# A change to a kernel

A Trainium2 kernel in Tile. Each change is traced through the code before it is run; then its result is given, and at the end why.

## The inputs

From the reference program:

~~~python
kernel_name = 'mk_gnn_ffn_d2_gnn_r32_03c08d'
~~~

The reference program's inputs, by name, type and shape:

~~~text
x: float32 [3125, 256]
src: int32 [50000]
dst: int32 [50000]
L0_gnn_weight: float32 [256, 256]
L0_gnn_bias: float32 [256]
L0_ffn_gamma: float32 [256]
L0_ffn_beta: float32 [256]
L0_ffn_Wr: float32 [256, 8]
L0_ffn_br: float32 [8]
L0_ffn_W1: float32 [8, 256, 512]
L0_ffn_b1: float32 [8, 512]
L0_ffn_W2: float32 [8, 512, 256]
L0_ffn_b2: float32 [8, 256]
L1_gnn_W1: float32 [256, 256]
L1_gnn_b1: float32 [256]
L1_gnn_W2: float32 [256, 256]
L1_gnn_b2: float32 [256]
L1_gnn_W3: float32 [256, 256]
L1_gnn_b3: float32 [256]
L1_ffn_router_w: float32 [32, 256]
L1_ffn_router_b: float32 [32]
L1_ffn_W1: float32 [32, 256, 64]
L1_ffn_b1: float32 [32, 64]
L1_ffn_W2: float32 [32, 64, 256]
L1_ffn_b2: float32 [32, 256]
~~~

## The kernel

This version passes the check below. Parts that the changes do not touch are left out, as marked.

~~~python
import heapq
import math
from contextlib import ExitStack
from types import SimpleNamespace
import concourse.bass as bass
import concourse.tile as tile
from concourse import mybir
from concourse._compat import with_exitstack
F32 = mybir.dt.float32
F32R = mybir.dt.float32r
F16 = mybir.dt.float16
BF16 = mybir.dt.bfloat16
I32 = mybir.dt.int32
U32 = mybir.dt.uint32
AF = mybir.ActivationFunctionType
OP = mybir.AluOpType
AX = mybir.AxisListType
PSUM = bass.MemoryType.PSUM
DRAM = bass.MemoryType.DRAM
N = 3125
D = 256
E = 50000
NB = 25
NP = 3128
WD = 20
EPS = 1e-5
CH = [256] * 12 + [56]
CW = 256
ND = (8, 7, 7, 7)
NDA = max(ND)
DEV = 5
def ends(e):
    u = min(max(e / E, 0), 1)
    return N * u * u, 2 * N * u * math.sqrt(u * (1 - u) / E)
def at_column(c):
    u = math.sqrt(c / N)
    return E * u, math.sqrt(E * u * (1 - u))
def sparse_tiles():
    m, d = at_column(256 * min(ND))
    n = math.ceil((E - m + DEV * d + 160) / 128)
    t = []
    for i in range(n):
        (c0, d0), (c1, d1) = (ends(E - 128 * (n - k)) for k in (i, i + 1))
        lo = math.floor(c0 - DEV * d0) - 1
        t.append((lo, min(math.ceil(c1 + DEV * d1) + 2, NP) - lo))
    for i in range(0, n, TB):
        w = max(x[1] for x in t[i:i + TB])
        t[i:i + TB] = [(min(lo, NP - w), w) for lo, _ in t[i:i + TB]]
    return t
TB = 4
NGB = 12
SP = sparse_tiles()
NS = len(SP)
ES = E - 128 * NS
NO = next(t for t in range(NS) if SP[t][0] >= 256 * NDA)
EA = ES + 128 * NO
def edge_groups():
    def width(e, k):
        s = N * ((min(e + k, E) / E) ** 2 - (e / E) ** 2)
        return math.ceil(s + 4 * s / math.sqrt(k)) + 1
# ... lines 61 to 71 left out
GR = edge_groups()
NG = len(GR)
GE = 20
GS = next(g for g in range(NG) if GR[g][1] == 1)
KA = 2
ORDER = []
# ... lines 78 to 83 left out
POS = {t: i for i, (g, t) in enumerate(ORDER)}
GORD = [g for g, t in ORDER if t == GR[g][0] + GR[g][1] - 1]
NA = len(ORDER)
ET = NA + NS - NO
ETP = -(-ET // GE) * GE
ETX = ETP + NO
FC = 256 * NDA + 112
ZC = FC + WD
BC = ZC + 2 * D
CS = BC + TB * 59
E0, H0, PG0, P0 = 8, 512, 256, 32
E1, H1, PG1, P1 = 32, 64, 128, 56
L0, L1 = 28, 40
RW = 260
SPARE = 3200
XR = SPARE + 256
W1C = 2 * H0 + 4
W2C = 4 * D
ZK = 2048.0
@with_exitstack
def gnn_moe_kernel(ctx: ExitStack, tc: tile.TileContext, io, dbg=None):
    nc = tc.nc
    dbg = dbg or {}
    V, S, G, T = nc.vector, nc.scalar, nc.gpsimd, nc.tensor
    ctx.enter_context(tc.manual_schedule())
    big = ctx.enter_context(tc.tile_pool(name="big", bufs=1))
    cst = ctx.enter_context(tc.tile_pool(name="cst", bufs=1))
    dr = ctx.enter_context(tc.tile_pool(name="dr", bufs=1, space=DRAM))
    AP_ = big.tile([128, NB, WD + NP], F16, name="A")
    A = AP_[:, :, WD:]
    X1 = dr.tile([XR, D], F32, name="X1")
    ZS = [dr.tile([NB, 128, 2 * D], F16, name=f"ZS{i}") for i in range(2)]
    R0 = dr.tile([P0 * PG0, RW], F32, name="R0")
    SPR = dr.tile([128, RW], F32, name="SPR")
    R1 = dr.tile([P1 * PG1, RW], F32, name="R1")
    W1S = dr.tile([E0, 128, W1C], F32, name="W1S")
    W2S = dr.tile([E0, 128, W2C], F32, name="W2S")
    def zslot(k):
        return A[:, k, ZC:ZC + 2 * D].rearrange("p (t d) -> p t d", t=2)
    def xslot(k):
        return xl_ if k == NB - 1 else zslot(k + 1).rearrange("p a b -> p (a b)").bitcast(F32)
    def rows_of(j):
        return 128 if j < NB - 1 else NP - 128 * (NB - 1)
    def valid_of(j):
        return 128 if j < NB - 1 else N - 128 * (NB - 1)
    few = cst.tile([128, 16], F32, name="few")
    mdeg, ih, iy, sh, half, pf, one32, mh_ = (few[:, i:i + 1] for i in range(8))
    wg = few[:, 8:10]
    ioh = cst.tile([128, 128], F16, name="ioh")
    with tc.tile_pool(name="tmp", bufs=1) as tmp:
        it = tmp.tile([128, 128], I32, name="it")
        G.iota(it, pattern=[[1, 128]], base=0, channel_multiplier=0)
        V.tensor_copy(ioh, it)
        pi = tmp.tile([128, 1], I32, name="pi")
        G.iota(pi, pattern=[[0, 1]], base=0, channel_multiplier=1)
        V.tensor_copy(pf, pi)
    ident = cst.tile([128, 128], F32, name="ident")
    V.tensor_scalar(ident, ioh[:, :128], pf, None, op0=OP.is_equal)
    ident16 = cst.tile([128, 128], F16, name="ident16")
    V.tensor_copy(ident16, ident)
    tri = cst.tile([128, 128], F16, name="tri")
    V.tensor_scalar(tri, ioh[:, :128], pf, None, op0=OP.is_gt)
    badi = cst.tile([1, 4], I32, name="badi")
    xl_ = cst.tile([128, D], F32, name="xlast")
    mv0 = cst.tile([128, NB, 2], F32, name="mv0")
    c16 = cst.tile([128, 2], F16, name="c16")
# ... lines 150 to 153 left out
    spacer = cst.tile([1, 1], F32, name="spacer")
    V.memset(mh_, -0.5)
    mhalf = mh_.to_broadcast([128, NB])
    ids = cst.tile([128, NB], I32, name="ids")
    G.iota(ids, pattern=[[128, NB]], base=0, channel_multiplier=1)
    gam = cst.tile([128, 4], F32, name="gam")
    wr = cst.tile([128, 2, E0], F32, name="wr")
    rw = cst.tile([128, 2, E1], F32, name="rw")
    brb = cst.tile([128, E0], F32, name="brb")
    rbb = cst.tile([128, E1], F32, name="rbb")
    deg = cst.tile([128, NB], F32, name="deg")
    post = cst.tile([128, NB], F32, name="post")
    dinv = cst.tile([128, NB], F32, name="dinv")
    G.memset(half, 0.5)
    st0 = {}
    sc = cst.tile([128, 48], F32, name="sc")
    sci = cst.tile([128, 8], I32, name="sci")
    nsc = [0]
    def scalar_col():
        nsc[0] += 1
        return sc[:, nsc[0] - 1:nsc[0]]
    def pow2(bound):
        s, si = scalar_col(), scalar_col()
        t = sci[:, 0:4]
        V.tensor_scalar(t[:, 0:1], bound.bitcast(I32), 23, None, op0=OP.logical_shift_right)
        V.tensor_scalar(t[:, 1:2], t[:, 0:1], 20.0, -1.0, op0=OP.max, op1=OP.mult)
        V.tensor_scalar(t[:, 2:3], t[:, 1:2], 268.0, None, op0=OP.add)
        V.tensor_scalar(s.bitcast(I32), t[:, 2:3], 23, None, op0=OP.logical_shift_left)
        V.tensor_scalar(t[:, 3:4], t[:, 2:3], -1.0, 254.0, op0=OP.mult, op1=OP.add)
        V.tensor_scalar(si.bitcast(I32), t[:, 3:4], 23, None, op0=OP.logical_shift_left)
        return s, si
    def all_max(col, ps, name="psm"):
        p = ps.tile([128, 512], F32, name=name)[:, :128]
        T.transpose(p, col.to_broadcast([128, 128]), ident)
        r = scalar_col()
        V.tensor_reduce(r, p, axis=AX.X, op=OP.max)
        return r
    def abs_max(r, ap):
        V.tensor_reduce(r, ap, axis=AX.X, op=OP.max, apply_absolute_value=True)
    steps, cur, seq = [0.0], [0.0], [0]
    todo = []
    def later(n, f, *a):
        seq[0] += 1
        heapq.heappush(todo, (cur[0] + n, seq[0], f, a))
    def advance(g):
        for dt in g:
            later(dt, advance, g)
            return
    def spawn(n, f, *a):
        later(n, lambda: advance(f(*a)))
    def tick(n=1.0):
        steps[0] += n
        while todo and todo[0][0] <= steps[0]:
            t, _, f, a = heapq.heappop(todo)
            cur[0] = t
            f(*a)
        cur[0] = steps[0]
    def drain():
        while todo:
            tick(max(todo[0][0] - steps[0], 0.01))
    LA = 7
    with tc.tile_pool(name="ab", bufs=1) as ab, \
         tc.tile_pool(name="aw", bufs=LA + 3) as aw, \
         tc.tile_pool(name="ah", bufs=10) as ahp, \
         tc.tile_pool(name="wp", bufs=2) as wp, \
         tc.tile_pool(name="aps", bufs=2, space=PSUM) as aps, \
         tc.tile_pool(name="aps1", bufs=1, space=PSUM) as aps1:
        key = ab.tile([128, ETX], F32, name="key")
        sT = key.bitcast(I32)
        nc.sync.dma_start(sT, io["srcT"])
        t2 = ab.tile([128, ETX], F32, name="t2")
        nc.scalar.dma_start(t2.bitcast(I32), io["dstT"])
        eo = ab.tile([128, ETX], F32, name="eo")
        nc.sync.dma_start(eo.bitcast(I32), io["eo"].to_broadcast([128, ETX]))
        ep = ab.tile([128, ETX], F32, name="ep")
        nc.scalar.dma_start(ep.bitcast(I32), io["ep"].to_broadcast([128, ETX]))
        wdt = ab.tile([128, ETX], F16, name="wdt")
        nc.sync.dma_start(wdt, io["wdt"].to_broadcast([128, ETX]))
        t = wp.tile([128, 512], F32, name="w")
# ... lines 233 to 239 left out
        iok = ab.tile([128, NB * WD], F16, name="iok")
        iot = ab.tile([128, 128, TB], F16, name="iot")
        V.tensor_copy(iot, ioh[:, :, None].to_broadcast([128, 128, TB]))
        it = wp.tile([128, 512], F32, name="w").bitcast(I32)[:, :NB * WD]
        G.iota(it, pattern=[[1, NB * WD]], base=0, channel_multiplier=0)
        V.tensor_copy(iok, it)
        zer = ab.tile([128, WD], F16, name="zer")
        V.memset(zer, 0.0)
        t1 = ab.tile([128, ETX], F32, name="t1")
        slo = ab.tile([128, ETX], F16, name="slo")
        khi = ab.tile([128, 2, ETX], F16, name="khi")
        kp, shi = khi[:, 0], khi[:, 1]
        dst = ab.tile([128, ETX], F32, name="dst")
        sti = ab.tile([1, ETX], I32, name="sti")
# ... lines 254 to 280 left out
        def bad():
            m = ab.tile([128, 8], F32, name="bad")
# ... lines 283 to 306 left out
        ini = ab.tile([128, RW], F32, name="ini")
        G.memset(ini, 0.0)
        G.iota(ini[:, RW - 1:RW].bitcast(I32), pattern=[[0, 1]], base=SPARE, channel_multiplier=1)
        ini1 = ab.tile([128, RW], F32, name="ini1")
# ... lines 311 to 316 left out
        def spare(i):
            q = P0 // 4
            G.dma_start(R0.rearrange("(g s p) c -> s p g c", p=128, s=2)[i % 2, :, i // 2 * q:(i // 2 + 1) * q],
                        (ini, ini1)[i % 2][:, None, :RW].to_broadcast([128, q, RW]))
        for i in range(8):
            later(2 + 5 * i, spare, i)
        def stats(k):
            b = ab.tile([128, 6], F32, name="bnx")
            V.bn_stats(b, xslot(k))
            V.bn_aggr(mv0[:, k], b)
        OH, BH, DH, RH = {}, {}, {}, {}
        RB = 4
        def regs(eng, i, n):
            return nc.values_load_multi_w_load_instructions(
                sti[0:1, i:i + n], engines=(eng.engine,), min_val=0, max_val=FC + WD - min(g[4] for g in GR),
                skip_runtime_bounds_check_because="columns are held below FC")[1]
        def window(v, g):
            return AP_[:, :, bass.ds(v, GR[g][4])]
        def hots(b):
            lo, n = b * TB, min(TB, ET - b * TB)
            o = ahp.tile([128, 128, TB], F16, name="o")
            V.tensor_tensor(o[:, :, :n], iot[:, :, :n], slo[:, None, lo:lo + n].to_broadcast([128, 128, n]), op=OP.is_equal)
            d = ahp.tile([128, 2, NB, TB], F16, name="d")
            q = 0 if lo < NA else 1
            V.tensor_tensor(d[:, q:, :, :n], iot[:, None, :NB, :n].to_broadcast([128, 2 - q, NB, n]),
                            khi[:, q:, None, lo:lo + n].to_broadcast([128, 2 - q, NB, n]), op=OP.is_equal)
            for i in range(n):
                t = ORDER[lo + i][1] if lo + i < NA else lo + i
                OH[t], BH[t], DH[t] = o[:, :, i], d[:, 0, :, i], d[:, 1, :, i]
        def hot(g, t):
            n = NB * GR[g][4]
            r = aw.tile([128, NB * WD], F16, name="r")
            V.tensor_scalar(r[:, :n], iok[:, :n], key[:, POS[t]:POS[t] + 1], None, op0=OP.is_equal)
            RH[t] = r[:, :n]
        pieces = [(i, e, k) for e in range(E0) for k in range(2) for i in range(2)]
        pb1 = aps1.tile([128, 2, E0 * 4], F32, name="pb1")
        nrm = ab.tile([128, 2, 2 * E0], F32, name="nrm")
        def piece(i, e, k):
            x = wp.tile([128, 512], F32, name="w")
            nc.sync.dma_start(x, io["w1" if i == 0 else "w2"][e, :, k * 512:(k + 1) * 512])
            yield 12
            j = ab.tile([128, 512], BF16, name="junk")
            S.activation(j, x, AF.Square, accum_out=nrm[:, i, 2 * e + k:2 * e + k + 1])
            if i == 0:
                for c in range(4):
                    T.matmul(pb1[:, k, e * 4 + c:e * 4 + c + 1], x[:, c * 128:(c + 1) * 128], gam[:, 2 + k:3 + k],
                             start=True, stop=True)
                    yield 0.5
            elif e == E0 - 1 and k == 1:
                yield 2
                yield from bound(0)
                yield from bound(1)
        for n, q in enumerate(pieces):
            spawn(40 + 8.2 * n, piece, *q)
        b1t = ab.tile([128, E0 * 4], F32, name="b1t")
        nc.scalar.dma_start(b1t.rearrange("p (e c) -> p e c", e=E0), io["b1"].rearrange("e p c -> p e c"))
        loc = ab.tile([128, 8], F32, name="loc")
        wbd = [scalar_col(), scalar_col()]
        wsc = []
        def bound(i):
            p = aps.tile([128, 512], F32, name="pl")[:, :2 * E0]
            T.matmul(p, one32.to_broadcast([128, 128]), nrm[:, i], start=True, stop=True)
            yield 2
            V.tensor_reduce(wbd[i], p, axis=AX.X, op=OP.max)
            V.tensor_scalar(wbd[i], wbd[i], 2.0, None, op0=OP.mult)
            yield 1
            G.tensor_tensor(wbd[i], wbd[i], half, op=OP.pow)
            if i == 0:
                abs_max(loc[:, 2:3], gam[:, 0:2])
                V.tensor_add(b1t, b1t, pb1[:, 0])
                V.tensor_add(b1t, b1t, pb1[:, 1])
                abs_max(loc[:, 3:4], b1t)
                nc.sync.dma_start(W1S[:, :, 2 * H0:].rearrange("e p c -> p e c"), b1t.rearrange("p (e c) -> p e c", e=E0))
                yield 4
                gmax = all_max(loc[:, 2:3], aps, "pl")
                bmax = all_max(loc[:, 3:4], aps, "pl")
                yield 4
                V.tensor_mul(wbd[0], wbd[0], gmax)
                wsc.append(pow2(wbd[0]))
                V.tensor_scalar(loc[:, 4:5], wbd[0], 16.0, bmax, op0=OP.mult, op1=OP.add)
                s, si = pow2(loc[:, 4:5])
                st0["si"] = si
                V.tensor_copy(sh, s)
                V.tensor_scalar(ih, wsc[0][1], 1.0 / ZK, None, op0=OP.mult)
                V.tensor_scalar(wg, gam[:, 0:2], wsc[0][0], None, op0=OP.mult)
                pr = aps.tile([128, 512], F32, name="pl")[:, :E0]
                for k in range(2):
                    T.matmul(pr, gam[:, 2 + k:3 + k].to_broadcast([128, 128]), wr[:, k], start=k == 0, stop=k == 1)
                yield 4
                V.tensor_add(brb, brb, pr)
                for k in range(2):
                    V.tensor_scalar(wr[:, k], wr[:, k], gam[:, k:k + 1], 1.0 / ZK, op0=OP.mult, op1=OP.mult)
            else:
                yield 4
                wsc.append(pow2(wbd[1]))
                V.tensor_mul(iy, st0["si"], wsc[1][1])
        pdeg = aps1.tile([128, NB], F32, name="pdeg")
# ... lines 414 to 418 left out
        for idx in range(-LA, len(ORDER)):
# ... lines 420 to 430 left out
            if t == t0:
                pcur[g] = aps.tile([128, 512], F32, name="ph" if g >= GS else "pl", bufs=3 if g >= GS else 2)[:, :NB * w]
# ... lines 433 to 437 left out
            if edge:
                u0, m = GR[g + 1][:2]
                for u in range(u0, u0 + m):
                    T.matmul(p.rearrange("p (a b) -> p a b", b=w)[:, :, w - 1], OH[u], BH[u], start=False,
                             stop=last and u == u0 + m - 1)
            if last:
                p = p.rearrange("p (a b) -> p a b", b=w)
# ... lines 445 to 447 left out
                else:
                    if fl % RB == 0:
                        va = regs(S, fl, min(RB, NG - KA - fl))
                    S.activation(window(va[fl % RB], g), p, AF.Copy)
                fl += 1
            if idx == 50:
                spawn(0, bad)
            tick()
        for k in range(NB):
            (nc.sync if k % 2 == 0 else nc.scalar).dma_start(xslot(k), io["x"][k * 128:(k + 1) * 128])
# ... lines 458 to 463 left out
        for k in range(NB):
            stats(k)
        drain()
        V.tensor_scalar(deg, pdeg, 1.0, None, op0=OP.max)
        kb = A[:, NB - 2, CS:CS + NS]
        V.tensor_sub(kb[:, NO:], dst[:, NA:ET], ep[:, NA:ET])
# ... lines 470 to 473 left out
        with tc.If(again > 0):
            AP2 = AP_.rearrange("p a b -> p (a b)")
            V.memset(AP2, 0.0)
            dR = wp.tile([128, 4, 128], I32, name="w")
            nc.sync.dma_start(dR, io["dstR"])
            dF = wp.tile([128, 4, 128], F32, name="w")
            V.tensor_copy(dF, dR)
            amin = ab.tile([128, 4], F32, name="amin")
            V.tensor_reduce(amin, dF, axis=AX.X, op=OP.min)
            pa = aps.tile([128, 512], F32, name="ph", bufs=3)
            for j in range(4):
                T.transpose(pa[:, j * 128:(j + 1) * 128], amin[:, j:j + 1].to_broadcast([128, 128]), ident)
            dst, ep, eo, t1, t2, shi, sti, key = (t[:, :ETP] for t in (dst, ep, eo, t1, t2, shi, sti, key))
            V.tensor_copy(ep, pa[:, :ETP])
            V.tensor_sub(dst, dst, ep)
            mrel = ab.tile([128, 1], F32, name="mrel")
            V.tensor_reduce(mrel, dst, axis=AX.X, op=OP.max)
            mra = all_max(mrel, aps, "pl")
            npi = ab.tile([1, 4], I32, name="npi")
            V.tensor_scalar(npi[:, 0:1], mra[0:1], 1.0 / WD, 0.5 / WD + 0.501, op0=OP.mult, op1=OP.add)
            pc = ab.tile([128, 1], F32, name="pc")
            V.memset(pc, 0.0)
            npr = nc.values_load(npi[0:1, 0:1], min_val=1, max_val=NP // WD + 2)
            with tc.For_i(0, npr, 1):
# ... lines 498 to 508 left out
                with tc.For_i(0, ETP, GE) as i:
                    for u in range(GE):
                        r = aw.tile([128, NB * WD], F16, name="r")
                        V.tensor_scalar(r, iok, key[:, bass.ds(i + u, 1)], None, op0=OP.is_equal)
                        o = aw.tile([128, 128], F16, name="o1", bufs=2)
                        V.tensor_tensor(o, ioh, slo[:, bass.ds(i + u, 1)].to_broadcast([128, 128]), op=OP.is_equal)
                        p = aps.tile([128, 512], F32, name="ph", bufs=3)[:, :NB * WD]
                        T.matmul(p, o, r, start=True, stop=True)
                        s = aw.tile([128, NB * WD], F16, name="r")
# ... lines 518 to 524 left out
    SZ = 1024.0
    Y = 0.4
    def split_w(pool, xl, i, w):
        wh = pool.tile([128, 2, D], F32R, name="gwh")
        wl = pool.tile([128, 2, D], F32R, name="gwlo")
        f = xl.tile([128, 2, D], F32, name="x")
        nc.sync.dma_start(f, io["gw"][i])
        b = pool.tile([128, D], F32, name="gbb")
        nc.sync.dma_start(b, io["gbias"][i].to_broadcast([128, D]))
        yield 8
        S.activation(wh, f, AF.Copy)
        yield 2
        V.tensor_sub(wl, f, wh.bitcast(F32))
        w.extend((wh, wl, b))
    pclk = [0.0]
    def pool_busy(n):
        pclk[0] = max(pclk[0], cur[0]) + n
        return pclk[0] - cur[0]
    def open_pools(st, dense):
        P = SimpleNamespace(dense=dense)
        for name, bufs, space in (("zp", NB if dense else 0, None), ("gb", 0 if dense else NGB, None),
                                  ("xl", 3 if dense else 4, None), ("gw", 1, None), ("ev", 1 if dense else 3, None),
                                  ("wk", 2, None), ("rwp", 2 if dense else 3, None), ("pg", 2, PSUM), ("sp", 2, PSUM), ("pw", 2, PSUM),
                                  ("px", 1, PSUM)):
            if bufs:
                setattr(P, name, st.enter_context(tc.tile_pool(name=name, bufs=bufs, **({"space": space} if space else {}))))
        P.evs = 1 if dense else 3
        return P
    def ztile(P, k):
        return P.zp.tile([128, 2, D], F16, name="z") if P.dense else zslot(k)
    def make_z(P, table, deg, zs):
        t = P.rwp.tile([128, 2, RW], F32, name="row")[:, 0]
        mv = t[:, :2 * NB].rearrange("p (k c) -> p k c", c=2)
        rs, nb = (t[:, i * NB:(i + 1) * NB] for i in (2, 3))
        B, fs = 4, {}
        z = [ztile(P, k) for k in range(NB)]
        xs = [t.rearrange("p a b -> p (a b)").bitcast(F32) for t in z]
        for k in range(NB):
            nc.sync.dma_start(xs[k], table[k * 128:(k + 1) * 128])
        def first(k):
            b = P.gw.tile([128, 6], F32, name="bnz", bufs=2)
            V.bn_stats(b, xs[k])
            V.bn_aggr(mv[:, k], b)
        def second(lo):
            hi = min(lo + B, NB)
            a = lambda t: t[:, lo:hi]
            G.tensor_scalar(a(rs), mv[:, lo:hi, 1], EPS, None, op0=OP.add)
            G.tensor_tensor(a(rs), a(rs), a(deg), op=OP.mult)
            G.tensor_tensor(a(rs), a(rs), a(mhalf), op=OP.pow)
            G.tensor_scalar(a(nb), a(rs), -SZ, None, op0=OP.mult)
            G.tensor_scalar(a(rs), a(rs), SZ, None, op0=OP.mult)
            G.tensor_tensor(a(nb), mv[:, lo:hi, 0], a(nb), op=OP.mult)
        def third(k):
            if k % 2 == 0:
                fs[0] = P.xl.tile([128, 2, D], F32, name="x")
            f = fs[0][:, k % 2]
            S.activation(f, xs[k], AF.Identity, scale=rs[:, k:k + 1], bias=nb[:, k:k + 1])
            S.activation(z[k][:, 0], f, AF.Copy)
            V.tensor_sub(z[k][:, 1], f, z[k][:, 0])
            if not P.dense:
                nc.sync.dma_start(zs[k], z[k].rearrange("p t d -> p (t d)"))
        for k in range(NB + B + 3):
# ... lines 587 to 590 left out
            if k >= B + 3:
                third(k - B - 3)
        return z
    SPB = []
    for t in range(NS):
        lo, wd = SP[t]
        SPB.append(A[:, t // TB, BC + t % TB * wd:BC + (t % TB + 1) * wd])
    def aggregate(P, z, w, epi, nd, gap, table=None, eye=False, zs=None, go=None, on_step=None, both=2):
        evac, pend, turn = set(), [0], [cur[0]]
        st = SimpleNamespace(g=0, n=0, rdy=[], buf={})
        st.opened = opened = set()
        tiles = [t for t in range(NS) if sum(SP[t]) > 256 * nd] if nd < len(CH) else []
        rows = zs.rearrange("k p c -> (k p) c") if zs is not None else None
        sps = {}
        def segments(t):
            lo, wd = SP[t]
            for c in range(nd, len(CH)):
                a, b = max(lo, CW * c), min(lo + wd, CW * c + CH[c])
                if a < b:
                    yield c, a, b
        touch = {c: [t for t in tiles if any(x[0] == c for x in segments(t))] for c in range(nd, len(CH))}
        def collect(c, ps):
# ... lines 613 to 618 left out
            ah = P.ev.tile([128, 2, CW], F32R, name="ah")[:, :, :cw]
            al = P.ev.tile([128, 2, CW], F32R, name="al")[:, :, :cw]
# ... lines 621 to 629 left out
            if table is not None:
                x = P.xl.tile([128, 2, D], F32, name="x")
                nc.sync.dma_start(x[:n, :len(js)], table[js[0] * 128:js[0] * 128 + n * len(js)].rearrange("(i p) d -> p i d", p=n))
            p = P.pw.tile([128, 2, D], F32, name="pw")
# ... lines 634 to 640 left out
        def gather():
            while st.g < min(len(tiles), st.n + NGB) and pclk[0] <= steps[0] + 3 and go(0):
                t = tiles[st.g]
                b = st.buf[t] = P.gb.tile([128, 2, D], F16, name="g")
                G.memset(spacer, 0.0)
                G.indirect_dma_start(out=b.rearrange("p t d -> p (t d)"), out_offset=None, in_=rows,
                                     in_offset=bass.IndirectOffsetOnAxis(ap=sidx[:, t:t + 1], axis=0))
                st.rdy.append(steps[0] + pool_busy(2.5) + 6)
                st.g += 1
        def begin(c):
            while c - 2 >= nd and c - 2 not in evac:
                tick(0.5)
            sps[c] = P.sp.tile([128, 2, CW], F32, name="sp")
# ... lines 654 to 685 left out
        for c, k in turns:
# ... lines 687 to 689 left out
            if k == 0:
                while c >= 2 and c - 2 not in evac:
                    tick(0.5)
                ps[c] = P.pg.tile([128, 2, CW], F32, name="pg")
# ... lines 694 to 709 left out
    rt = ctx.enter_context(tc.tile_pool(name="rt", bufs=1))
    pexs = [(rt.tile([128, (P0, P1)[i]], F32, name=f"pex{i}"), rt.tile([1, 64], I32, name=f"pei{i}")) for i in range(2)]
    def either(f):
        n, most = nsc[0], 0
        for dense in (False, True):
            most, nsc[0] = max(most, nsc[0]), n
            with tc.If(nc.values_load(badi[0:1, 0:1], min_val=0, max_val=1) > 0 if dense else
                       nc.values_load(badi[0:1, 0:1], min_val=0, max_val=1) < 1):
                steps[0] = cur[0] = pclk[0] = 0.0
                with ExitStack() as st:
                    f(open_pools(st, dense))
        nsc[0] = max(most, nsc[0])
    class Router:
        def __init__(self, pool, ne, page, npages, picks, bias, pex, pei):
            self.ne, self.page, self.npages, self.picks, self.bias = ne, page, npages, picks, bias
            f = lambda name, n=ne, t=F32: pool.tile([128, n], t, name=f"{name}{ne}")
# ... lines 726 to 730 left out
            self.nid = pool.tile([128, len(CH), ne], F16, name=f"nid{ne}")
            self.new = pool.tile([128, len(CH), ne], F16, name=f"new{ne}")
# ... lines 733 to 736 left out
        def top(self, wk, ps, nb, n, st):
            ne, pk = self.ne, self.picks
            l = wk.tile([128, 2, ne], F32, name="l", bufs=1)[:n, :nb]
# ... lines 740 to 742 left out
            m8 = wk.tile([128, 2, 8], F32, name="m8", bufs=1)
            i8 = wk.tile([128, 2, 8], U32, name="i8", bufs=1)
# ... lines 745 to 750 left out
            fi = wk.tile([128, pk, 2], F32, name="fi", bufs=1)
            V.tensor_copy(fi[:n, :, :nb], i8[:n, :nb, :pk].rearrange("p i k -> p k i"))
            yield Y
            h = wk.tile([128, pk, 2, ne], F16, name="hot")
# ... lines 755 to 759 left out
        def place(self, wk, ps, hot, nb, n, st):
# ... lines 761 to 763 left out
            if pk == 2:
                mask = wk.tile([128, 2, ne], F16, name="mask", bufs=1)
# ... lines 766 to 782 left out
            t = lambda name, *sh, ty=F32: wk.tile([128, *sh], ty, name=name, bufs=1)
# ... lines 784 to 833 left out
            si = wk.tile([128, pk, 2], I32, name="si")
            V.tensor_copy(si[:n, :, :nb], sf[:n, :, :nb])
            st["si"] = si
        def table(self, wk, xl, ps):
            m = len(CH) * self.ne
            nid, new = (t.rearrange("p s e -> p (s e)") for t in (self.nid, self.new))
            a = xl.tile([128, 2, D], F32, name="x")[:, 0].bitcast(F16)[:, :m]
            b = xl.tile([128, 2, D], F32, name="x")[:, 0].bitcast(F16)[:, :m]
# ... lines 842 to 845 left out
            pe = wk.tile([128, 1], F32, name="pe", bufs=1)
# ... lines 847 to 853 left out
    def scatter(table, where, rows, before):
        G.memset(spacer, 0.0)
        ins = G.indirect_dma_start(out=table, out_offset=bass.IndirectOffsetOnAxis(ap=where, axis=0),
                                   in_=rows, in_offset=None)
        for o in before:
            tc.declare_no_dep(ins.ins, o.ins, reason="distinct rows")
        before.append(ins)
        pool_busy(2.6)
    def transposed(px, get, nb, n):
        pt = px.tile([128, 2, 256], F32, name="pt")
        for i in range(nb):
            for h in range(2):
                T.transpose(pt[:, h, i * 128:i * 128 + n], get(i)[:, h * 128:(h + 1) * 128], ident[:n, :n])
        steps[0] += 0.95 * nb
        return pt
    def logits(ps, xt, w, ne, nb, n):
        for i in range(nb):
            for h in range(2):
                T.matmul(ps[:n, i * ne:(i + 1) * ne], xt[:, h, i * 128:i * 128 + n], w[:, h], start=h == 0, stop=h == 1)
        steps[0] += nb
    def row_stats(wk, u, nb, n, m):
        b = wk.tile([128, 2, 6], F32, name="bn6", bufs=1)
        for i in range(nb):
            V.bn_stats(b[:n, i], u[:n, i])
            yield 0.8
        for i in range(nb):
            V.bn_aggr(m[:n, i], b[:n, i])
        yield Y
    def z_of_x(P, zs, also):
        t = P.rwp.tile([128, 2, RW], F32, name="row")[:, 0]
        rs, nb = t[:, :NB], t[:, NB:2 * NB]
        V.tensor_scalar(rs, mv0[:, :, 1], 1.0 / SZ ** 2, EPS / SZ ** 2, op0=OP.mult, op1=OP.add)
        V.tensor_mul(rs, rs, deg)
        z, fs = [], {}
        for k in range(NB):
            for lo, hi in ((0, 3), (3, 9), (9, NB)):
                if k == lo:
                    G.tensor_tensor(rs[:, lo:hi], rs[:, lo:hi], mhalf[:, lo:hi], op=OP.pow)
                    G.tensor_tensor(nb[:, lo:hi], mv0[:, lo:hi, 0], rs[:, lo:hi], op=OP.mult)
                    G.tensor_scalar(nb[:, lo:hi], nb[:, lo:hi], -1.0, None, op0=OP.mult)
            z.append(zslot(k))
            if k % 2 == 0:
                fs[0] = P.xl.tile([128, 2, D], F32, name="x")
            f = fs[0][:, k % 2]
            S.activation(f, xslot(k), AF.Identity, scale=rs[:, k:k + 1], bias=nb[:, k:k + 1])
            S.activation(z[k][:, 0], f, AF.Copy)
            V.tensor_sub(z[k][:, 1], f, z[k][:, 0])
            nc.sync.dma_start(zs[k], z[k].rearrange("p t d -> p (t d)"))
            also(k)
        return z
    def first_conv(P):
        gw, xl, wk, rwp, px = P.gw, P.xl, P.wk, P.rwp, P.px
        nd = len(CH) if P.dense else ND[0]
        pind = px.tile([128, 512], F32, name="psm")
        V.memset(pind[:, :NB], 0.0)
        def one_hots(b):
            if b * TB < NS:
                n, wd = min(TB, NS - b * TB), SP[b * TB][1]
                V.tensor_tensor(A[:, b, BC:BC + n * wd].rearrange("p (t c) -> p t c", t=n),
                                ioh[:, None, :wd].to_broadcast([128, n, wd]),
                                kb[:, b * TB:b * TB + n, None].to_broadcast([128, n, wd]), op=OP.is_equal)
        z = make_z(P, io["x"], deg, None) if P.dense else z_of_x(P, ZS[0], one_hots)
        r0 = Router(gw, E0, PG0, P0, 2, brb, *pexs[0])
        w = []
        for j in range(min(2 * nd, NB)):
# ... lines 919 to 923 left out
        def others():
            c0 = CW * nd
            for lo in range(c0, NP, 512):
                hi = min(lo + 512, NP)
                ts = [t for t in range(NS) if SP[t][0] < hi and sum(SP[t]) > lo]
                pr = P.sp.tile([128, 2, CW], F32, name="sp").rearrange("p a b -> p (a b)")
# ... lines 930 to 934 left out
                row = xl.tile([128, 2, D], F32, name="x").rearrange("p a b -> p (a b)")
# ... lines 936 to 965 left out
        def halves(n):
            i, e, c = n // 4 % 2, n // 8, n % 4
            f = xl.tile([128, D], F32, name="f", bufs=1 if P.dense else 2)
            nc.sync.dma_start(f, io["w1" if i == 0 else "w2"][e, :, c * D:(c + 1) * D])
            yield 5
            b = xl.tile([128, 2, D], F16, name="wb", bufs=1 if P.dense else 2)
# ... lines 972 to 981 left out
        def epi0(js, p, x):
            nb, n, nv, j0 = len(js), rows_of(js[0]), valid_of(js[0]), js[0]
            u = xl.tile([128, 2, D], F32, name="x")
# ... lines 985 to 990 left out
            m = wk.tile([128, 2, 2], F32, name="m", bufs=1)
            yield from row_stats(wk, u, nb, n, m)
            nc.sync.dma_start(X1[j0 * 128:j0 * 128 + nb * n].rearrange("(i p) d -> p i d", p=n), u[:n, :nb])
            r = wk.tile([128, 3, 2], F32, name="r", bufs=1)
# ... lines 995 to 1002 left out
            zf = xl.tile([128, 2, D], F32, name="x")
# ... lines 1004 to 1006 left out
            row = rwp.tile([128, 2, RW], F32, name="row")
# ... lines 1008 to 1014 left out
            xt = xl.tile([128, 2, 256], F32, name="x")
# ... lines 1016 to 1018 left out
            ps = px.tile([128, 2, 256], F32, name="pt").rearrange("p a b -> p (a b)")
# ... lines 1020 to 1024 left out
            d = wk.tile([128, 2, 2], F32, name="d", bufs=1)
# ... lines 1026 to 1035 left out
            ps = px.tile([128, 512], F32, name="psm")
# ... lines 1037 to 1046 left out
        r0.table(wk, xl, px.tile([128, 512], F32, name="psm"))
    either(first_conv)
    with tc.tile_pool(name="ww", bufs=2) as ww, tc.tile_pool(name="mr", bufs=2) as mr, \
         tc.tile_pool(name="mx", bufs=2) as mx, tc.tile_pool(name="mh", bufs=2) as mh, \
         tc.tile_pool(name="pt", bufs=1, space=PSUM) as ptp, tc.tile_pool(name="ph", bufs=4, space=PSUM) as php, \
         tc.tile_pool(name="py", bufs=2, space=PSUM) as pyp:
        WA, WB, WT, RWS, XT, HT = {}, {}, {}, {}, {}, {}
        dep = []
        def expert(table, p, n, most):
            return nc.values_load_multi_w_load_instructions(
                table[0:1, p:p + n], engines=(nc.sync.engine,), min_val=0, max_val=most,
                skip_runtime_bounds_check_because="an expert's number is a position in a row of all the experts")[1]
        def rows0(p):
            RWS[p] = mr.tile([128, 2, RW], F32, name="rw_", bufs=3)
            nc.sync.dma_start(RWS[p], R0[p * PG0:(p + 1) * PG0].rearrange("(s p) c -> p s c", p=128))
        def first0(p):
            WA[p] = ww.tile([128, W1C], F32, name="w1")
            e, = expert(pexs[0][1], p, 1, E0 - 1)
            nc.sync.dma_start(WA[p], W1S[bass.ds(e, 1)].rearrange("a p c -> p (a c)"))
        def second0(p):
            w2 = ww.tile([128, W2C], F32, name="w2")
            e, = expert(pexs[0][1], p, 1, E0 - 1)
            nc.sync.dma_start(w2, W2S[bass.ds(e, 1)].rearrange("a p c -> p (a c)"))
            b2 = mr.tile([128, D], F32, name="b2")
            nc.sync.dma_start(b2, io["b2"][bass.ds(e, 1)].to_broadcast([128, D]))
            WB[p] = w2, b2
        def turn0(p):
            rw_ = RWS.pop(p)
            z = rw_[:, :, :D].bitcast(F16).rearrange("p s (t d) -> p s t d", t=2)
            pt = ptp.tile([128, 2, 2, 256], F16, name="pt")
# ... lines 1077 to 1080 left out
            x = mx.tile([128, 2, 2, 256], F16, name="xh", bufs=3)
# ... lines 1082 to 1084 left out
            wt = mr.tile([128, 4, 2], F32, name="wt", bufs=6)
# ... lines 1086 to 1092 left out
        def up0(p):
# ... lines 1094 to 1096 left out
            hh = mh.tile([128, 2, 4, 256], F16, name="hh")
            for c in range(4):
                ph = php.tile([128, 512], F32, name="ph")[:, :256]
                for i, (k, a, b) in enumerate([(k, a, b) for k in range(2) for a, b in ((0, 0), (0, 1), (1, 0))]):
                    T.matmul(ph, wv[:, a, k, c * 128:(c + 1) * 128], x[:, b, k], start=i == 0, stop=i == 5)
                g = mh.tile([128, 256], F32, name="g")
# ... lines 1103 to 1106 left out
        def down0(p):
# ... lines 1108 to 1110 left out
            py = pyp.tile([128, 2, D], F32, name="py")
# ... lines 1112 to 1114 left out
            o = mx.tile([128, 2, D], F32, name="o")
# ... lines 1116 to 1148 left out
    def other_convs(P):
        gw, xl, wk, rwp, px = P.gw, P.xl, P.wk, P.rwp, P.px
# ... lines 1151 to 1162 left out
        def ones_norm(i):
            ps = px.tile([128, 512], F32, name="psm")
            w = xl.tile([128, 2, D], F32, name="x")
            nc.sync.dma_start(w, io["gw"][i])
            yield 8
            wa = xl.tile([128, 2, D], F32, name="x").rearrange("p a b -> p (a b)").bitcast(F16)[:, :2 * D]
# ... lines 1169 to 1176 left out
        def layer(i, z):
# ... lines 1178 to 1181 left out
            if not last:
                zmax = gw.tile([128, NB], F32, name=f"zmax{i}")
                V.memset(zmax, 0.0)
            def before():
# ... lines 1186 to 1190 left out
                ds_ = st_["ds"] = gw.tile([128, NB], F32, name="ds")
# ... lines 1192 to 1201 left out
                if not last:
# ... lines 1203 to 1208 left out
                    st_["dn"] = gw.tile([128, NB], F32, name="dn")
# ... lines 1210 to 1216 left out
            def on_step(c, k, opened):
                begun[0] = opened
                if c == nd - 1:
                    passed.add(k)
            def free(k):
                if P.dense:
                    return len(passed) == NB
                return k in passed and (k // 2 < nd or k // 2 in begun[0])
            def epi(js, p, x):
                nb, n, j0 = len(js), rows_of(js[0]), js[0]
                u = xl.tile([128, 2, D], F32, name="x")
# ... lines 1228 to 1237 left out
                else:
                    out = xl.tile([128, 2, D], F32, name="x").bitcast(F16).rearrange("p i (t d) -> p i t d", t=2)
# ... lines 1240 to 1270 left out
            def epi_last(js, u, x):
                nb, n, nv, j0 = len(js), rows_of(js[0]), valid_of(js[0]), js[0]
                row = rwp.tile([128, 2, RW], F32, name="row")
                V.scalar_tensor_tensor(row[:n, :nb, :D], u[:n, :nb], 0.0, x[:n, :nb], op0=OP.max, op1=OP.add)
                yield 1.5
                m = wk.tile([128, 2, 2], F32, name="m", bufs=1)
                yield from row_stats(wk, row[:, :, :D], nb, n, m)
                r = wk.tile([128, 2], F32, name="r")
# ... lines 1279 to 1287 left out
                xn = xl.tile([128, 2, D], F32, name="x")
# ... lines 1289 to 1295 left out
                xt = xl.tile([128, 2, 256], F32, name="x")
# ... lines 1297 to 1299 left out
                ps = px.tile([128, 2, 256], F32, name="pt").rearrange("p a b -> p (a b)")
# ... lines 1301 to 1304 left out
                ps = px.tile([128, 512], F32, name="psm")
# ... lines 1306 to 1317 left out
        def spare(i):
            q = P1 // 7
            nc.sync.dma_start(R1.rearrange("(g p) c -> p g c", p=128)[:, i * q:(i + 1) * q],
                              SPR[:, None, :].to_broadcast([128, q, RW]))
# ... lines 1322 to 1327 left out
        r1.table(wk, xl, px.tile([128, 512], F32, name="psm"))
# ... lines 1329 to 1332 left out
    with tc.tile_pool(name="ww", bufs=8) as ww, tc.tile_pool(name="mr", bufs=6) as mr, \
         tc.tile_pool(name="mx", bufs=3) as mx, tc.tile_pool(name="mo", bufs=4) as mo, \
         tc.tile_pool(name="pt", bufs=2, space=PSUM) as ptp, tc.tile_pool(name="ph", bufs=2, space=PSUM) as php, \
         tc.tile_pool(name="py", bufs=2, space=PSUM) as pyp:
        W, RWS, XN, XT, HT = {}, {}, {}, {}, {}
        outs = []
        hts = []
        for i in range(3):
            h = mx.tile([128, 128], F32, name=f"ht{i}", bufs=1)
            V.memset(h[H1:H1 + 1], 1.0)
            hts.append(h)
        EB = 4
        def load1(p):
            if p % 2 == 0:
                t = mr.tile([128, 2, RW], F32, name="rw_")
# ... lines 1348 to 1352 left out
            w1 = ww.tile([128, 2, H1], F32, name="w1")
            nc.sync.dma_start(w1, io["m1"][bass.ds(e, 1)].rearrange("a p (k h) -> p (a k) h", k=2))
            w2 = ww.tile([H1 + 1, D + 1], F32, name="w2")
            nc.sync.dma_start(w2, io["m2"][bass.ds(e, 1)].rearrange("a p c -> p (a c)"))
            W[p] = (w1, w2)
        def norm1(p):
            XN[p] = mx.tile([128, D], F32, name="xn")
            S.activation(XN[p], RWS[p][:, :D], AF.Identity, scale=RWS[p][:, D:D + 1], bias=RWS[p][:, D + 1:D + 2])
        def turn1(p):
            pt = ptp.tile([128, 2, 128], F32, name="pt")
            x = XN.pop(p)
            for h in range(2):
                T.transpose(pt[:, h], x[:, h * 128:(h + 1) * 128], ident)
            x = mx.tile([128, 2, 128], F32, name="xt")
            S.activation(x, pt, AF.Copy)
            XT[p] = x
        def up1(p):
            ph = php.tile([128, 128], F32, name="ph")
            x = XT.pop(p)
            for k in range(2):
                T.matmul(ph[:H1], W[p][0][:, k], x[:, k], start=k == 0, stop=k == 1)
            h = hts[p % 3]
            S.activation(h[:H1], ph[:H1], AF.Relu, bias=W[p][1][:H1, D:D + 1])
            HT[p] = h
        def down1(p):
            py = pyp.tile([128, D], F32, name="py")
            T.matmul(py, HT[p][:H1 + 1], W[p][1][:, :D], start=True, stop=True)
            o = mo.tile([128, D], F32, name="o")
            V.scalar_tensor_tensor(o, py, 0.0, RWS[p][:, :D], op0=OP.max, op1=OP.add)
            G.memset(spacer, 0.0)
            ins = G.indirect_dma_start(
                out=io["out"], out_offset=bass.IndirectOffsetOnAxis(ap=RWS[p][:, D + 3:D + 4].bitcast(I32), axis=0),
                in_=o, in_offset=None, bounds_check=N - 1, oob_is_err=False)
            for q in outs:
                tc.declare_no_dep(ins.ins, q.ins, reason="distinct rows")
            outs.append(ins)
        AHEAD = 5
        def pages1(lo, hi):
            for i in range(lo - AHEAD - 2, hi + 1):
                if lo <= i + AHEAD + 2 < hi:
                    load1(i + AHEAD + 2)
                if lo <= i + 2 < hi:
                    norm1(i + 2)
                if lo <= i + 1 < hi:
                    turn1(i + 1)
                if lo <= i < hi:
                    up1(i)
                if lo <= i - 1 < hi:
                    down1(i - 1)
# ... lines 1402 to 1406 left out
_OUT = (N, D)
# ... lines 1408 to 1414 left out
    own, before = np.full(ETX, E - 1), np.full(ETX, E - 1)
# ... lines 1416 to 1460 left out
def declare(nc, arrays):
    io = {k: nc.dram_tensor(f"in_{k}", v.shape, mybir.dt.from_np(v.dtype), kind="ExternalInput").ap()
          for k, v in arrays.items()}
    io["out"] = nc.dram_tensor("out_0", _OUT, F32, kind="ExternalOutput").ap()
    return io
def kernel(**inputs):
    import concourse.bacc as _bacc
    from concourse.bass_utils import run_bass_kernel_spmd as _run
    arrays = lay_out(inputs)
    nc = _bacc.Bacc("TRN2", target_bir_lowering=False, num_devices=1)
    io = declare(nc, arrays)
    with tile.TileContext(nc) as tc:
        gnn_moe_kernel(tc, io)
    r = _run(nc, [{f"in_{k}": v for k, v in arrays.items()}], core_ids=[0])
    return r.results[0]["out_0"]
~~~

## The check

Each version is built for the chip and then run in the instruction-level simulator with its race detector on. The run must end, and the outputs must be finite and agree with the reference within bounds. A version can fail by a data race, a semaphore race, a deadlock, NaN or inf, wrong values, a read of memory that it has not written, or a refusal by the build. The simulator fills memory that was never written with NaN and refuses most reads of bytes that still belong to an earlier tile. Tile gives a tile its slot at its first write; tiles of one tag take their slots in the order in which the code first writes them, while other ready work may be reordered; a deadlock over slots is found when the kernel is built.

## Change 1, to the kernel above

~~~diff
--- before.py
+++ after.py
@@ -320,10 +320,22 @@
                         (ini, ini1)[i % 2][:, None, :RW].to_broadcast([128, q, RW]))
         for i in range(8):
             later(2 + 5 * i, spare, i)
-        def stats(k):
-            b = ab.tile([128, 6], F32, name="bnx")
-            V.bn_stats(b, xslot(k))
-            V.bn_aggr(mv0[:, k], b)
+        xs = ab.tile([128, 3, NB], F32, name="xs")
+        def load_x(k):
+            to = xl_.bitcast(F16) if k == NB - 1 else zslot(k + 1).rearrange("p a b -> p (a b)")
+            nc.sync.dma_start(to, io["x"][k * 128:(k + 1) * 128].bitcast(F16))
+        def junk():
+            return ab.tile([128, D], BF16, name="junk")
+        def sum_x(k):
+            S.activation(junk(), xslot(k), AF.Copy, accum_out=xs[:, 0, k:k + 1])
+            if k == NB - 1:
+                V.tensor_scalar(xs[:, 1], xs[:, 0], -1.0 / D, None, op0=OP.mult)
+        def square_x(k):
+            S.activation(junk(), xslot(k), AF.Square, bias=xs[:, 1, k:k + 1], accum_out=xs[:, 2, k:k + 1])
+        for k in range(NB):
+            later(10 + 2 * k, load_x, k)
+            later(70 + 4 * k, sum_x, k)
+            later(180 + 4 * k, square_x, k)
         OH, BH, DH, RH = {}, {}, {}, {}
         RB = 4
         def regs(eng, i, n):
@@ -348,24 +360,24 @@
             r = aw.tile([128, NB * WD], F16, name="r")
             V.tensor_scalar(r[:, :n], iok[:, :n], key[:, POS[t]:POS[t] + 1], None, op0=OP.is_equal)
             RH[t] = r[:, :n]
-        pieces = [(i, e, k) for e in range(E0) for k in range(2) for i in range(2)]
+        pieces = [(i, e, k) for i in range(2) for e in range(E0) for k in range(2)]
         pb1 = aps1.tile([128, 2, E0 * 4], F32, name="pb1")
-        nrm = ab.tile([128, 2, 2 * E0], F32, name="nrm")
+        gram = aps1.tile([128, 2, 128], F32, name="gram")
         def piece(i, e, k):
             x = wp.tile([128, 512], F32, name="w")
             nc.sync.dma_start(x, io["w1" if i == 0 else "w2"][e, :, k * 512:(k + 1) * 512])
             yield 12
-            j = ab.tile([128, 512], BF16, name="junk")
-            S.activation(j, x, AF.Square, accum_out=nrm[:, i, 2 * e + k:2 * e + k + 1])
-            if i == 0:
-                for c in range(4):
+            v = x.bitcast(BF16).rearrange("p (c t) -> p c t", t=2)[:, :, 1]
+            for c in range(4):
+                u = v[:, c * 128:(c + 1) * 128]
+                T.matmul(gram[:, i], u, u, start=e + k + c == 0, stop=e == E0 - 1 and k == 1 and c == 3)
+                if i == 0:
                     T.matmul(pb1[:, k, e * 4 + c:e * 4 + c + 1], x[:, c * 128:(c + 1) * 128], gam[:, 2 + k:3 + k],
                              start=True, stop=True)
-                    yield 0.5
-            elif e == E0 - 1 and k == 1:
+                yield 0.5
+            if e == E0 - 1 and k == 1:
                 yield 2
-                yield from bound(0)
-                yield from bound(1)
+                yield from bound(i)
         for n, q in enumerate(pieces):
             spawn(40 + 8.2 * n, piece, *q)
         b1t = ab.tile([128, E0 * 4], F32, name="b1t")
@@ -374,11 +386,15 @@
         wbd = [scalar_col(), scalar_col()]
         wsc = []
         def bound(i):
-            p = aps.tile([128, 512], F32, name="pl")[:, :2 * E0]
-            T.matmul(p, one32.to_broadcast([128, 128]), nrm[:, i], start=True, stop=True)
+            m = ab.tile([128, 128], F32, name="diag")
+            V.tensor_tensor(m, gram[:, i], ident, op=OP.mult)
+            V.tensor_reduce(loc[:, 5:6], m, axis=AX.X, op=OP.max)
+            yield 3
+            p = aps.tile([128, 512], F32, name="pl")[:, :128]
+            T.transpose(p, loc[:, 5:6].to_broadcast([128, 128]), ident)
             yield 2
             V.tensor_reduce(wbd[i], p, axis=AX.X, op=OP.max)
-            V.tensor_scalar(wbd[i], wbd[i], 2.0, None, op0=OP.mult)
+            V.tensor_scalar(wbd[i], wbd[i], 1.1, None, op0=OP.mult)
             yield 1
             G.tensor_tensor(wbd[i], wbd[i], half, op=OP.pow)
             if i == 0:
@@ -453,18 +469,16 @@
             if idx == 50:
                 spawn(0, bad)
             tick()
-        for k in range(NB):
-            (nc.sync if k % 2 == 0 else nc.scalar).dma_start(xslot(k), io["x"][k * 128:(k + 1) * 128])
         for idx in range(NA, ET):
             while made * TB < min(idx + LA + 4, ET):
                 hots(made)
                 made += 1
             T.matmul(pdeg, OH[idx], DH[idx], start=False, stop=idx == ET - 1)
             tick(0.5)
-        for k in range(NB):
-            stats(k)
         drain()
         V.tensor_scalar(deg, pdeg, 1.0, None, op0=OP.max)
+        V.tensor_copy(mv0[:, :, 0], xs[:, 0])
+        V.tensor_copy(mv0[:, :, 1], xs[:, 2])
         kb = A[:, NB - 2, CS:CS + NS]
         V.tensor_sub(kb[:, NO:], dst[:, NA:ET], ep[:, NA:ET])
         V.tensor_sub(kb[:, :NO], dst[:, ETP:], ep[:, ETP:])
@@ -882,7 +896,7 @@
     def z_of_x(P, zs, also):
         t = P.rwp.tile([128, 2, RW], F32, name="row")[:, 0]
         rs, nb = t[:, :NB], t[:, NB:2 * NB]
-        V.tensor_scalar(rs, mv0[:, :, 1], 1.0 / SZ ** 2, EPS / SZ ** 2, op0=OP.mult, op1=OP.add)
+        V.tensor_scalar(rs, mv0[:, :, 1], 1.0 / D / SZ ** 2, EPS / SZ ** 2, op0=OP.mult, op1=OP.add)
         V.tensor_mul(rs, rs, deg)
         z, fs = [], {}
         for k in range(NB):
@@ -890,7 +904,7 @@
                 if k == lo:
                     G.tensor_tensor(rs[:, lo:hi], rs[:, lo:hi], mhalf[:, lo:hi], op=OP.pow)
                     G.tensor_tensor(nb[:, lo:hi], mv0[:, lo:hi, 0], rs[:, lo:hi], op=OP.mult)
-                    G.tensor_scalar(nb[:, lo:hi], nb[:, lo:hi], -1.0, None, op0=OP.mult)
+                    G.tensor_scalar(nb[:, lo:hi], nb[:, lo:hi], -1.0 / D, None, op0=OP.mult)
             z.append(zslot(k))
             if k % 2 == 0:
                 fs[0] = P.xl.tile([128, 2, D], F32, name="x")
~~~

### Trace

1. Hunks in order.
- Hunk 1: `stats` goes. New are `xs` (ab, [128,3,25] F32), `load_x`, `junk`, `sum_x`, `square_x`, queued by `later` at 10+2k, 70+4k, 180+4k. It touches `zslot(1..24)` in A, `xl_` and the tag "junk".
- Hunk 2: `pieces` becomes i-outermost. `nrm` is replaced by a PSUM tile `gram` [128,2,128] in `aps1`. `piece` multiplies a bf16 view of `x` by itself.
- Hunk 3: `bound` takes the diagonal of `gram`, using a new "diag" tile, `loc[:, 5:6]`, the tag "pl" and the factor 1.1.
- Hunk 4: the late x loads and the `stats` loop go; two copies fill `mv0`.
- Hunks 5 and 6: `z_of_x` gains 1/D in two constants.

2. Where does `load_x` write, and does anything else use those bytes? `zslot(k+1)` is `A[:, k+1, ZC:ZC+512]`. FC = 256*8+112 = 2160 and ZC = 2180. In `AP_` columns that is 2200 to 2711. Windows start at most at FC+WD-min(w) = 2180-min(w) and are w wide, with w at most 20. The highest end is 2180+w-min(w), below 2200. So a window evacuated at any tick misses the slots, by declared range as well as by value. `kb` starts at CS = 2692+236 = 2928 in A, beyond the slot's end of 2692. For k=0 the slot is 1, for k=23 it is 24, and k=24 goes to `xl_`, which is the mapping of `xslot`. The initial clearing of A lies in left-out lines, so its extent and time are not visible.

3. Shapes of the load. The source is 128 rows of 256 F32, as F16 [128,512]; the destination is 2*256 F16, or `xl_` [128,256] F32 seen as 512 F16. Both sides have one dtype, so no cast is needed and SP may issue it. The bytes are an exact copy. Could the F16 view produce NaN? The low half of an F32 can look like an F16 NaN, but a DMA copy does no arithmetic, and the readers use the F32 view through `xslot`. The Trainium skill does not say that a copy inspects values; a small doubt stays here.

4. Order of the statistics. Loads are emitted at 10..58, sums at 70..166, squares at 180..276. `xs[:, 1]` is written for all 25 columns inside `sum_x(24)` at 166, after the twenty-five accumulators of `xs[:, 0]`. `square_x(0)` at 180 reads `xs[:, 1, 0:1]`. The heap pops by time, so the writer always precedes the reader in the program, and Tile sets the waits. `drain()` empties what remains before the `mv0` copies. Every column of row 2 is written by k=0..24. This closes.

5. Are the ACT instructions legal? Copy with an accumulator has the default bias; Square takes a [128,1] F32 pointer as bias. The bf16 output goes to SBUF, and the accumulator sums fp32 results into an F32 column. The Trainium skill's page on activation tables states that sum as fp32. The old `piece` already wrote a bf16 "junk" beside an F32 `accum_out`. "junk" has one slot and each of its tiles has a single access, the ACT instruction that writes it, so the reuse chain follows the written order on one engine and cannot form a cycle.

6. Values in `z_of_x`. `mv0[:, :, 1]` now holds the sum of (x-mean)^2. Times 1/D/SZ^2 plus EPS/SZ^2, times deg, to the power -0.5 gives SZ/sqrt((var+eps)*deg), as before. `nb` = sum * rs * (-1/D) = -mean*rs. The printed `make_z` for the dense case builds its own `mv` and reads `io["x"]`, so it does not see the new meaning. No other printed line reads `mv0`.

7. PSUM space. "pl" takes 2 banks, "ph" 3, `pb1` 1, `pdeg` 1, which is 7; `gram` is 1024 bytes, hence one bank, making 8 of 8. A further tag in the left-out lines would break this, but none is printed; the printed `all_max` calls with `aps` name "pl".

8. Can the two groups in the one `gram` bank harm each other? Piece n starts at 40+8.2n and its matmuls lie at +12 to +13.5. n=0: 52 to 53.5. n=7: 109.4 to 110.9. n=15, the last with i=0: 175 to 176.5. n=16, the first with i=1: 183.2. So group 0 has all 64 matmuls issued before group 1's `start`, and PE matmuls complete in program order. The start at n=16 clears the bank's written bits but not its data, and nothing accumulates into `gram[:, 0]` afterwards. `e + k + c == 0` is true once per i; the stop is at e=7, k=1, c=3. The interleaved `pb1` matmuls write another bank. `bound(0)` reads at about 179; Tile serialises a VectorE read against PE writes in one bank. No collision follows.

9. Operands of the product. `x.bitcast(BF16)` gives 1024 elements; `[:, :, 1]` is the high half with step 2, [128,512]. Slices of 128 give [128,128] on both sides, both bf16, with fp32 output of 128 columns. Legal, though the stride may be slow.

10. Is the new bound still an upper bound? The diagonal entry j adds the squares of all columns congruent to j modulo 128 over e, k, c and p. For w1 it contains both k halves of any hidden column; for w2 it contains all four hidden chunks of any output column. Truncation to bf16 loses under 2^-7 relative, about 1.6% in the square, and 1.1 covers that. `pow2` with exponent field e scales by 2^(141-e), so a value below the bound stays under 2^15, inside F16. The hidden limit 16*wbd+bmax follows from a normalised row of norm at most 16. The tighter scale does not overflow. Lines in `halves`, `up0` and `down0` are left out.

11. Tensors in `bound`. `V.tensor_tensor(m, gram[:, i], ident)` has one PSUM and one SBUF input, all F32. `loc` has 8 columns and column 5 is not used by other printed lines. The transpose of the broadcast has the form of `all_max`. `bound(0)` needs `pb1` complete: all its matmuls are in pieces 0..15. `bound(1)` at about 308 needs `st0["si"]`, set near 193. Closed by those times.

12. Does "pl" run out of slots? `bound(0)` moves from about 308 to 179. `p` is held two ticks and `pr` four; the two `all_max` tiles are reduced at once. So `bound` holds one slot at a time, leaving one for an open `pcur` with g < GS. Two open low groups would block it, but ORDER is left out; the old `bound` also lay near idx 300, inside a loop of roughly 317 entries. This remains a risk that cannot be settled on the printed lines.

13. Slots of "w": a piece holds its tile until +13.5, and piece n+2 comes at +16.4, so two buffers suffice. SBUF change in `ab`: +300 and +512, minus 512, 128 and 24, small.

14. Removed waits: the x loads moved off ACT's queue to SP entirely, and every reader of `xslot` follows its load in program order. `nrm` has no printed reader left.

15. Weighing: no fault was established. The remaining doubts are the slots of "pl" at the earlier time, a hidden PSUM tag, and the F16 view of F32 bytes. The riskiest new access is the write of `zslot` during window evacuation, closed by ZC = FC + WD against the bound `FC + WD - min(...)`. The forecast is a pass.

Verdict before the run: it passes the check (chance of passing: 75 in 100).

### Result

The version produced NaN or inf.

~~~text
NonfiniteError: in_x has 1038 nan elements, 1.5838623046875%
~~~

## Trying a fix

The message counts 1038 NaN elements in `in_x`, 1.5838623046875%. That percentage gives 65536 elements, which is 128 rows of 512 F16 values: one source view in `load_x`, `io["x"][k * 128:(k + 1) * 128].bitcast(F16)`. Change 1 added this view. It splits every F32 into two F16 elements, and the low mantissa half, or the high half, can have the F16 exponent all ones with a nonzero mantissa. The numbers themselves need not be NaN. Step 3 names the view but trusts that a copy is not checked; the run rejects its elements. The repair gives both sides their own dtype. `xslot(k)` already supplies that F32 destination for all 25 blocks. The bf16 view in `piece` takes only high halves, which stay finite for finite weights not near overflow, so it needs no change.

~~~diff
--- before.py
+++ after.py
@@ -323,6 +323,5 @@
         xs = ab.tile([128, 3, NB], F32, name="xs")
         def load_x(k):
-            to = xl_.bitcast(F16) if k == NB - 1 else zslot(k + 1).rearrange("p a b -> p (a b)")
-            nc.sync.dma_start(to, io["x"][k * 128:(k + 1) * 128].bitcast(F16))
+            nc.sync.dma_start(xslot(k), io["x"][k * 128:(k + 1) * 128])
         def junk():
             return ab.tile([128, D], BF16, name="junk")
~~~

Source and destination are now F32 [128, 256], the form the passing kernel used, so finite inputs are read as finite values. Bytes, slots, queue and times stay as they were, and no memory is added. The check stopped at a load, so later faults could have been hidden, such as one from the clearing of A. This leaves a moderate risk; a pass is more likely. Chance of passing: 80 in 100.

The patched version passed the check.

The run confirms that the F32 view passes, though not on a chip. The patch quiets the check: the same bytes reach the same places. It gives up nothing of the change, and NaN in real F32 values can still be reported. "both sides their own dtype" is false of the destination of blocks 0 to 23: `A` is F16, and `xslot` views it as F32; only `xl_`, for the last block, is F32 itself. The other hunks passed together and were not tested singly.

## Why change 1 failed

The rule comes from the message: a DMA source is tested for NaN in the dtype of its view, and about one low mantissa half in 32 has all five F16 exponent bits set. The F32 view of the source, `io["x"]` without a bitcast, protected the load before the change. On a chip no harm is expected (not run): the Trainium skill's page "DMA: Bandwidth & Descriptors" calls the default operation a memcpy and a cast a difference of dtypes.

The trace in hindsight. Step 3 went wrong. It asked "Could the F16 view produce NaN?", saw that "the low half of an F32 can look like an F16 NaN", then leaned on "a DMA copy does no arithmetic" and kept only a small doubt. That argues about the chip, while the question was the checker, whose list of failures has "NaN or inf" and does not limit it to the outputs.

The printed code held the arithmetic: an F32 `io["x"]` (the old load into `xslot` had no cast), 32768 low halves per load, five exponent bits, hence about a thousand NaN patterns in each of the 24 loads whose 128 rows are all valid (the last has 53 valid rows). Step 15 kept this as a remaining doubt, listed after the slots of "pl"; the patched version passed with the "pl" code unchanged.

Step 9 made the nearby distinction correctly: the bf16 view there takes `[:, :, 1]`, so the operands of the `gram` products are high halves only. In step 12 the "roughly 317 entries" cannot be recounted, since the lines that build `ORDER` are left out. In step 11 `bound(1)` starts at 310.2 (294.2 + 12 + 2 + 2), not 308, which changes nothing. The 2928 of step 2 for `CS` and the 175 of step 8 for the last w1 piece hold.

To carry over. When a change moves F32 data through a DMA under a 16-bit float view, count the low halves whose exponent bits are all ones, since this simulator tests the DMA source for NaN in the viewed dtype. An F32 view of the same bytes passed.
